# Input projection interleaved with the guessing round of the recurrence: two-step projection blocks, accumulation straight onto the projected PSUM, and re-counted semaphores

A Trainium2 kernel in raw Bass, reviewed for correctness before it was run.

## The reference

~~~python
import numpy as np
import jax
import jax.numpy as jnp
def _softmax(x, axis=-1):
    return jax.nn.softmax(x, axis=axis)
def _gelu(x):
    return jax.nn.gelu(x, approximate=True)
def _silu(x):
    return jax.nn.silu(x)
def _sigmoid(x):
    return jax.nn.sigmoid(x)
def _layernorm(x, axis=-1, eps=1e-05):
    m = jnp.mean(x, axis=axis, keepdims=True)
    v = jnp.var(x, axis=axis, keepdims=True)
    return (x - m) / jnp.sqrt(v + eps)
def _scatter_add(tgt, idx, src, axis=0):
    return tgt.at[idx].add(src)
def _segment_sum(src, seg, n):
    return jax.ops.segment_sum(src, seg, n)
kernel_name = 'mk_adaln_ffn_d1_seqx_r4_41576d'
def setup_inputs(seed: int=0):
    np.random.seed(seed)
    _w = jnp.asarray
    def _rec_inputs():
        import jax
        import jax.numpy as jnp
        _rk = jax.random.key(seed)
        x = -7.109e-05 + 0.9999 * jax.random.normal(jax.random.fold_in(_rk, 1), (2, 1024, 256), jnp.float32)
        _lenS = 1024 - jax.random.randint(jax.random.fold_in(_rk, 7), (2,), 0, max(1, 1024 // 4) + 1, jnp.int32)
        _lenS2 = 1024 - jax.random.randint(jax.random.fold_in(_rk, 8), (2,), 0, max(1, 1024 // 4) + 1, jnp.int32)
        cond_1024 = -0.00356592 + 0.997978 * jax.random.normal(jax.random.fold_in(_rk, 11), (2, 256), jnp.float32)
        return (x, cond_1024)
    x, cond_1024 = _rec_inputs()
    def _L0_cond_setup():
        import jax, jax.numpy as jnp
        import numpy as np
        N, T, D, H = (128, 128, 256, 256)
        key = jax.random.key(seed)
        k1, k2, k3, k4 = jax.random.split(key, 4)
        x = jax.random.normal(k1, (N, T, D), dtype=jnp.float32)
        h0 = jax.random.normal(k2, (N, H), dtype=jnp.float32)
        Wx = jax.random.normal(k3, (D, H), dtype=jnp.float32) / np.sqrt(D)
        Wh = jax.random.normal(k4, (H, H), dtype=jnp.float32) / np.sqrt(H)
        b = jnp.zeros((H,), dtype=jnp.float32)
        return {'x': x, 'h0': h0, 'Wx': Wx, 'Wh': Wh, 'b': b}
    _L0_cond_all = _L0_cond_setup()
    _L0_cond_in = {k: v for k, v in _L0_cond_all.items() if k in ('Wx', 'Wh', 'b')}
    del _L0_cond_all
    def _L0_ffn_setup():
        import jax, jax.numpy as jnp
        import numpy as np
        D_MODEL = 256
        N_EXPERTS = 8
        TOP_K = 2
        HIDDEN = 4 * D_MODEL
        key = jax.random.key(seed)
        ks = jax.random.split(key, 6)
        B, S = (2, 512)
        x = jax.random.normal(ks[0], (B, S, D_MODEL), dtype=jnp.float32)
        shared_w1 = jax.random.normal(ks[1], (HIDDEN, D_MODEL), dtype=jnp.float32) * 0.02
        shared_w2 = jax.random.normal(ks[2], (D_MODEL, HIDDEN), dtype=jnp.float32) * 0.02
        experts_w1 = jax.random.normal(ks[3], (N_EXPERTS, HIDDEN, D_MODEL), dtype=jnp.float32) * 0.02
        experts_w2 = jax.random.normal(ks[4], (N_EXPERTS, D_MODEL, HIDDEN), dtype=jnp.float32) * 0.02
        gate_w = jax.random.normal(ks[5], (N_EXPERTS, D_MODEL), dtype=jnp.float32) * 0.02
        return {'x': x, 'shared_w1': shared_w1, 'shared_w2': shared_w2, 'experts_w1': experts_w1, 'experts_w2': experts_w2, 'gate_w': gate_w}
    _L0_ffn_all = _L0_ffn_setup()
    _L0_ffn_in = {k: v for k, v in _L0_ffn_all.items() if k in ('shared_w1', 'shared_w2', 'experts_w1', 'experts_w2', 'gate_w')}
    del _L0_ffn_all
    return {'x': x, 'cond_1024': cond_1024, 'L0_cond_Wx': _L0_cond_in['Wx'], 'L0_cond_Wh': _L0_cond_in['Wh'], 'L0_cond_b': _L0_cond_in['b'], 'L0_ffn_shared_w1': _L0_ffn_in['shared_w1'], 'L0_ffn_shared_w2': _L0_ffn_in['shared_w2'], 'L0_ffn_experts_w1': _L0_ffn_in['experts_w1'], 'L0_ffn_experts_w2': _L0_ffn_in['experts_w2'], 'L0_ffn_gate_w': _L0_ffn_in['gate_w']}
def reference(x, cond_1024, L0_cond_Wx, L0_cond_Wh, L0_cond_b, L0_ffn_shared_w1, L0_ffn_shared_w2, L0_ffn_experts_w1, L0_ffn_experts_w2, L0_ffn_gate_w):
    import jax
    import jax.numpy as jnp
    def _L0_cond_ref(x, h0, Wx, Wh, b):
        import jax, jax.numpy as jnp
        import numpy as np
        N, T, D, H = (128, 128, 256, 256)
        xp = jnp.einsum('ntd,dh->nth', x, Wx) + b
        def step(prev_h, xp_t):
            next_h = jnp.tanh(xp_t + prev_h @ Wh)
            return (next_h, next_h)
        _, h = jax.lax.scan(step, h0, jnp.swapaxes(xp, 0, 1))
        return jnp.swapaxes(h, 0, 1)
    def _L0_ffn_ref(x, shared_w1, shared_w2, experts_w1, experts_w2, gate_w):
        import jax, jax.numpy as jnp
        import numpy as np
        D_MODEL = 256
        N_EXPERTS = 8
        TOP_K = 2
        HIDDEN = 4 * D_MODEL
        B, S, D = x.shape
        T = B * S
        x_flat = x.reshape(T, D)
        shared = jnp.einsum('td,dh->th', x_flat, shared_w1.T)
        shared = jnp.einsum('th,hd->td', jax.nn.silu(shared), shared_w2.T)
        gate_logits = x_flat @ gate_w.T
        top_k_gates, top_k_idx = jax.lax.top_k(gate_logits, TOP_K)
        top_k_gates = jax.nn.softmax(top_k_gates, axis=1)
        gates = jnp.zeros((T, N_EXPERTS), dtype=x.dtype)
        gates = gates.at[jnp.arange(T)[:, None], top_k_idx].set(top_k_gates)
        h = jnp.einsum('td,ehd->teh', x_flat, experts_w1)
        expert_out = jnp.einsum('teh,edh->ted', jax.nn.silu(h), experts_w2)
        selected = jnp.einsum('ted,te->td', expert_out, gates)
        return (shared + selected).reshape(B, S, D)
    x = x + _L0_ffn_ref(_L0_cond_ref(x, cond_1024, L0_cond_Wx, L0_cond_Wh, L0_cond_b), L0_ffn_shared_w1, L0_ffn_shared_w2, L0_ffn_experts_w1, L0_ffn_experts_w2, L0_ffn_gate_w)
    return x
_drawn_inputs = setup_inputs
def setup_inputs(seed=0):
    import zlib
    import numpy as np
    out = dict(_drawn_inputs(seed))
    spreads = {'L0_cond_b': (0.0, 0.395)}
    factors = {'cond_1024': 8.0}
    for name, (base, spread) in spreads.items():
        noise = np.random.default_rng([zlib.crc32(name.encode()), seed]).standard_normal(out[name].shape)
        drawn = base * np.exp(spread * noise) if base else spread * noise
        out[name] = jnp.asarray(drawn.astype(out[name].dtype))
    for name, factor in factors.items():
        out[name] = (out[name] * factor).astype(out[name].dtype)
    return out
~~~

## The kernel before

This version passed the check below.

Parts that the change does not touch are left out, as marked.

~~~python
from contextlib import ExitStack
import numpy as np
import concourse.bass as bass
from concourse import mybir
F32 = mybir.dt.float32
F16 = mybir.dt.float16
BF16 = mybir.dt.bfloat16
U32 = mybir.dt.uint32
ALU = mybir.AluOpType
ACT = mybir.ActivationFunctionType
AX = mybir.AxisListType
P = 128
B, T, D = 2, 1024, 256
HID = 1024
E = 8
SHARED = 0
TOP = 2
K = D // P
Q = HID // P
NTOK = B * T
C = P // B
L = T // C
COLS = C * B
EXACT_ROUNDS = 2
SPECULATIVE_ROUNDS = 1 + EXACT_ROUNDS
MAX_F16 = 65504.0
TOLERANCE = 2.0 ** -18
EXPECTED_SAME = P * K * (COLS - B)
TILES = NTOK // P
SLOT_TILES = (TOP * NTOK + E * (P - 1)) // P
COMMON_TILES = SLOT_TILES // 4 * 4 + 1
ALL_TILES = TILES + SLOT_TILES
ROW = D + 2
BANK = 512
HALVES = HID // BANK
TPB = BANK // P
WCOLS = K * HID + Q * D
MATRIX = WCOLS // 2
CHUNK = BANK
CHUNKS = WCOLS // CHUNK
FFNS = E + 1
EXPONENT = 14
STATE_SCALE = float(2 ** EXPONENT)
LEAST_MAX = 2.0 ** -40
EXPONENT_MASK = 0x7F800000
SCALE_BITS = float((EXPONENT + 2 * 127) << 23)
UP_UNSCALE = 2.0 ** (-2 * EXPONENT)
HIDDEN_SCALE = 1.0 / D
DOWN_UNSCALE = D * 2.0 ** (-2 * EXPONENT)
RING = 4
SORT_FROM = RING
SORT_TILES = TILES // 2
EARLY_CHUNKS = 4 * CHUNKS + 6
BOUND_BATCHES = ((0, 2), (2, 3), (3, 4), (4, 5), (5, 7), (7, FFNS))
FOUND_BY_DVE = BOUND_BATCHES[0][1]
FOUND_LATE = 6
FIND_TILES = 6
FINDS = (FFNS - FOUND_LATE) * CHUNKS // FIND_TILES
def build(nc, x_cols, x_rows, h0_cols, wx, wh, bias, weights, gate_cols, out):
    ctx = ExitStack()
    with ctx:
        def sb(name, shape, dt=F32):
            return ctx.enter_context(nc.sbuf_tensor(name, shape, dt))
        def sem(name):
            return ctx.enter_context(nc.semaphore(name))
        sorted_rows = nc.dram_tensor("sorted_rows", [SLOT_TILES * P, ROW], F32).ap()
# ... lines 67 to 75 left out
        tile_scales = sb("tile_scales", [P, ALL_TILES, 3])
        states = sb("states", [P, K, L + 1, COLS])
        space = sb("space", [P, 2 * K * NTOK])
        xT = space[:, 0:K * NTOK].rearrange("p (k n) -> p k n", k=K)
        xproj = space[:, K * NTOK:2 * K * NTOK].rearrange("p (k n) -> p k n", k=K)
        recurrence_w = sb("recurrence_w", [P, 2, K, D])
        wx_sb, wh_sb = recurrence_w[:, 0], recurrence_w[:, 1]
        bias_sb = sb("bias_sb", [P, K])
        gate_sb = sb("gate_sb", [P, K, E])
        identity = sb("identity", [P, P])
# ... lines 86 to 95 left out
        x_lo = sb("x_lo", [P, 2, K, P], F16)
        guess = x_hi
        wh_guess = x_lo[:].rearrange("p a k n -> p (a k n)").rearrange("p (k n) -> p k n", k=K)
        at = [0]
        def carve(*shape):
            n = int(np.prod(shape))
            v = space[:, at[0]:at[0] + n]
            at[0] += n
            assert at[0] <= 2 * K * NTOK
            if len(shape) == 1:
                return v
# ... lines 107 to 121 left out
        y_scale = carve(RING)
        n_drift = K * (COLS - B)
        drift = hidden[:, 0:n_drift].rearrange("p (k n) -> p k n", k=K)
        drift_ok = hidden[:, n_drift:2 * n_drift].rearrange("p (k n) -> p k n", k=K)
# ... lines 126 to 138 left out
        per_tile = carve(E, TILES)
        running = carve(E, TILES)
        restart = carve(E, TILES)
        slot_of = carve(E, TILES)
        masked = carve(TOP * TILES, E)
        filled = carve(E, TILES)
        tiles_of = carve(E)
        tiles_upto = carve(E)
        base = carve(E)
        slots = carve(TOP, TILES)
        ended = carve(SLOT_TILES, E)
        expert_of = carve(SLOT_TILES)
        is_expert = ended
        scale_parts = space[:, routing_at:routing_at + SLOT_TILES * E].rearrange("p (t e) -> p t e", e=E)
        Z = [[ctx.enter_context(nc.psum_tensor(f"z{p}{m}", [P, BANK], F32)) for m in range(K)] for p in range(2)]
        TR = [ctx.enter_context(nc.psum_tensor(f"tr{h}", [P, BANK], F32)) for h in range(HALVES)]
        PY = ctx.enter_context(nc.psum_tensor("py", [P, BANK], F32))
        PX = ctx.enter_context(nc.psum_tensor("px", [P, BANK], F32))
        wx_in, wh_in, x_in = sem("wx_in"), sem("wh_in"), [sem(f"x_in{n}") for n in range(NTOK // BANK)]
        bias_in, h0_in, gate_in = sem("bias_in"), sem("h0_in"), sem("gate_in")
        w_in = [sem(f"w_in{f}") for f in range(FFNS)]
        bound_ok, found = sem("bound_ok"), sem("found")
        bound_all_ok, split_ok = sem("bound_all_ok"), sem("split_ok")
        x_res_in = [sem(f"x_res_in{u}") for u in range(2)]
        xs_in = [sem(f"xs_in{u}") for u in range(RING)]
        consts = sem("consts")
        identity_ok, pad_ok = sem("identity_ok"), sem("pad_ok")
        xproj_mm, xproj_ok = sem("xproj_mm"), sem("xproj_ok")
        start_ok = sem("start_ok")
        z_mm = [sem(f"z_mm{m}") for m in range(K)]
        h_ok = [sem(f"h_ok{k}") for k in range(K)]
        start_ok_general = sem("start_ok_general")
        z_mm_general = [sem(f"z_mm_general{m}") for m in range(K)]
        h_ok_general = [sem(f"h_ok_general{k}") for k in range(K)]
        drift_counted, drift_summed, drift_known = sem("drift_counted"), sem("drift_summed"), sem("drift_known")
        guess_ok = sem("guess_ok")
        x_hi_general, x_lo_general, up_mm_general = (sem(n) for n in "x_hi_general x_lo_general up_mm_general".split())
        tiles_ok = sem("tiles_ok")
# ... lines 177 to 180 left out
            sem(n) for n in "x_hi_ok x_lo_ok up_mm hidden_ok tr_mm h_hi_ok h_lo_ok down_mm y_ok".split())
        row_mm, row_ok, row_copied = sem("row_mm"), sem("row_ok"), sem("row_copied")
        sorted_ok = [sem(f"sorted_ok{u}") for u in range(RING)]
        xs_mm, idx_ok = sem("xs_mm"), sem("idx_ok")
        summed, stored = sem("summed"), [sem(f"stored{u}") for u in range(RING)]
        added = sem("added")
        padded, padded_out = sem("padded"), sem("padded_out")
        pool_waited, sp_waited, act_waited = sem("pool_waited"), sem("sp_waited"), sem("act_waited")
        block = ctx.enter_context(nc.Block())
        GENERAL_ROUNDS = C - EXACT_ROUNDS
        def column(k, j):
            return states[:, k, bass.ds(j, 1), :].rearrange("p a n -> p (a n)")
        def weight(f, at, n, part):
            c, start = divmod(at, CHUNK)
            return w_split[:, bass.ds(f * (2 * WCOLS) + (2 * c + part) * CHUNK + start, n)]
        @block.sync
        def _(sp):
            sp.dma_start(wx_sb, wx).then_inc(wx_in, 16)
            for n in range(NTOK // BANK):
                sp.dma_start(xT[:, :, n * BANK:(n + 1) * BANK], x_cols[n]).then_inc(x_in[n], 16)
                if n == 0:
                    sp.dma_start(bias_sb[:], bias).then_inc(bias_in, 16)
            sp.dma_start(wh_sb, wh).then_inc(wh_in, 16)
            sp.dma_start(states[:, :, 0, 0:B], h0_cols).then_inc(h0_in, 16)
            sp.dma_start(gate_sb[:], gate_cols).then_inc(gate_in, 16)
            for f in range(FFNS):
                sp.dma_start(w_slots[:, f * CHUNKS + 1:(f + 1) * CHUNKS + 1].rearrange("p s c -> p (s c)"),
                             weights[f]).then_inc(w_in[f], 16)
            sp.wait_ge(pad_ok, 3)
            sp.dma_start(sorted_rows.rearrange("(t p) r -> p t r", p=P),
                         pad_row[:].unsqueeze(1).broadcast_to([P, SLOT_TILES, ROW])).then_inc(padded, 16)
            sp.dma_start(out[NTOK:NTOK + P, :], pad_row[:, 0:D]).then_inc(padded_out, 16)
            sp.wait_ge(logits_mm, 1)
            x_tiles = x_rows.rearrange("(t p) d -> t p d", p=P)
            out_tiles = out.rearrange("(t p) d -> t p d", p=P)
            def tile_of(dram, t):
                return dram[bass.ds(t, 1), :, :].rearrange("a p d -> (a p) d")
            for g in range(2):
                sp.dma_start(x_res[:, g], x_tiles[g]).then_inc(x_res_in[g], 16)
            def store(g, u, more):
                sp.wait_ge(summed, g + 1)
                sp.dma_start(tile_of(out_tiles, g), ys[:, u]).then_inc(stored[u], 16)
                if more:
                    sp.dma_start(x_res[:, u % 2], tile_of(x_tiles, g + 2)).then_inc(x_res_in[u % 2], 16)
            with sp.Fori(0, TILES // RING - 1) as i:
                for u in range(RING):
                    store(i * RING + u, u, True)
            sorted_tiles = sorted_rows.rearrange("(t p) r -> t p r", p=P)
            def load(t, u, refill):
                if refill:
                    sp.wait_ge(xs_mm, t - RING + 1)
                    sp.sem_inc(sp_waited, 1)
                    sp.wait_ge(idx_ok, t - RING + 1)
                sp.dma_start(xs[:, u], tile_of(sorted_tiles, t)).then_inc(xs_in[u], 16)
            sp.wait_ge(tiles_ok, 1)
            for u in range(RING):
                sp.wait_ge(sorted_ok[u], 16 * TOP * TILES // RING)
            for t in range(RING):
                load(t, t, False)
            for u in range(RING):
                store(TILES - RING + u, u, u < RING - 2)
            with sp.Fori(1, SLOT_TILES // RING) as i:
                for u in range(RING):
                    load(i * RING + u, u, True)
            for t in range(SLOT_TILES // RING * RING, SLOT_TILES):
                load(t, t % RING, True)
            for t in range(COMMON_TILES, SLOT_TILES):
                sp.wait_ge(xs_in[t % RING], 16 * (t // RING + 1))
        @block.gpsimd
        def _(pool):
# ... lines 251 to 259 left out
            for to, pattern, start, per_partition in (
                    (iota_e[:], [[1, E]], 0, 0), (iota_full[:], [[P, TILES]], 0, 0),
                    (iota_tile[:], [[1, SLOT_TILES]], 0, 0), (token_no[:], [[P, TILES]], 0, 1)):
                nc.gpsimd.iota(to, pattern=pattern, base=start, channel_multiplier=per_partition,
                               allow_small_or_imprecise_dtypes=True).then_inc(consts, 1)
            pool.wait_ge(pad_ok, 1)
            nc.gpsimd.iota(pad_row[:, D:D + 1], pattern=[[1, 1]], base=NTOK, channel_multiplier=1,
                           allow_small_or_imprecise_dtypes=True).then_inc(pad_ok, 2)
            def waited(semaphore, value):
                pool.wait_ge(semaphore, value)
                pool.sem_inc(pool_waited, 1)
            def reduce_bounds(n):
                start, end = BOUND_BATCHES[n]
                if n == 0:
                    pool.wait_ge(bound_ok, 1)
                else:
                    pool.wait_ge(found, (end - FOUND_BY_DVE) * CHUNKS)
                nc.gpsimd.partition_all_reduce(chunk_bound_all[:, start:end].rearrange("p f c -> p (f c)"),
# ... lines 278 to 294 left out
            reduce_bounds(len(BOUND_BATCHES) - 1)
            with pool.Fori(1, TILES // RING) as i:
                for u in range(RING):
                    waited(sorted_ok[u], i * (16 * TOP))
# ... lines 299 to 309 left out
            for u in range(RING):
                pool.wait_ge(stored[u], 16 * TILES // RING)
            with pool.Fori(0, SLOT_TILES // RING) as i:
                for u in range(RING):
                    add(i * RING + u, u)
            for t in range(SLOT_TILES // RING * RING, COMMON_TILES):
                add(t, t % RING)
            with pool.If(used > COMMON_TILES):
                for t in range(COMMON_TILES, SLOT_TILES):
                    add(t, t % RING)
        @block.vector
        def _(dve):
            links = [0]
            def link(instruction):
                links[0] += 1
                instruction.then_inc(chain, 1)
                dve.wait_ge(chain, links[0])
            nc.vector.memset(guess[:, 0, :, B:COLS], 0.0).then_inc(guess_ok, 1)
            dve.wait_ge(wh_in, 16)
            nc.vector.tensor_scalar(wh_guess, wh_sb, MAX_F16, -MAX_F16, ALU.min, ALU.max).then_inc(guess_ok, 1)
            dve.wait_ge(h0_in, 16)
            nc.vector.tensor_scalar(guess[:, 0, :, 0:B], states[:, :, 0, 0:B], MAX_F16, -MAX_F16,
                                    ALU.min, ALU.max).then_inc(guess_ok, 1)
            def next_start(h, count, started, ends=states[:, :, L]):
                for k in range(K):
                    dve.wait_ge(h[k], count)
                nc.vector.tensor_copy(states[:, :, 0, B:COLS], ends[:, :, 0:COLS - B]).then_inc(started, 1)
            def find_largest(f):
                dve.wait_ge(w_in[f], 16)
                return nc.vector.tensor_reduce(chunk_bound[:, f], w_slots[:, f * CHUNKS + 1:(f + 1) * CHUNKS + 1],
                                               AX.X, ALU.max, apply_absolute_value=True)
            def find_scales(n):
                start, end = BOUND_BATCHES[n]
# ... lines 343 to 392 left out
            for k in range(K):
                dve.wait_ge(h_ok[k], SPECULATIVE_ROUNDS * L)
            link(nc.vector.tensor_sub(drift, states[:, :, L, 0:COLS - B], states[:, :, 0, B:COLS]))
            link(nc.vector.tensor_mul(drift_ok, drift, drift))
# ... lines 397 to 401 left out
            same = dve.value_load(same_count_u[0:1, 0:1], min_val=0, max_val=EXPECTED_SAME)
            with dve.If(same != EXPECTED_SAME):
                next_start(h_ok, SPECULATIVE_ROUNDS * L, start_ok_general)
                with dve.Fori(1, GENERAL_ROUNDS) as r:
                    next_start(h_ok_general, r * L, start_ok_general)
                for g in range(2):
# ... lines 408 to 501 left out
            for g in range(TILES):
                hidden_low(g)
                if g + 2 < TILES:
                    states_low(g + 2, shared_states(g + 2), g % 2)
                else:
                    states_low(g + 2, PX[:, 0:D].rearrange("p (k n) -> p k n", k=K), g % 2)
                if g >= 1:
# ... lines 509 to 516 left out
                elif g < TILES - 1:
                    if g == 3:
                        find_scales(4)
                    scaled = BOUND_BATCHES[4][0] * CHUNKS
                    rounds = g - 2 if g < FIND_TILES else g - 3
                    split_upto(scaled if g == 2 else
                               scaled + -(-(FFNS * CHUNKS - scaled) * rounds // (TILES - 5)))
            residual(TILES - 1)
            index(0, 0, 16, False)
            def expert(t, u, n, again, fetch=True, index_next=True):
                hidden_low(t + TILES)
                if fetch:
                    states_low(t + (TILES + 2), PX[:, 0:D].rearrange("p (k n) -> p k n", k=K), u % 2)
                if index_next:
                    index(t + 1, (u + 1) % RING, n, again)
            for t in range(RING):
                expert(t, t, 16 * ((t + 1) // RING + 1), t + 1 >= RING)
            with dve.Fori(1, SLOT_TILES // RING) as i:
                for u in range(RING):
                    expert(i * RING + u, u, i * 16 + 16 * ((u + 1) // RING + 1), True)
            for t in range(SLOT_TILES // RING * RING, COMMON_TILES):
                expert(t, t % RING, 16 * ((t + 1) // RING + 1), True, fetch=False, index_next=t + 1 < COMMON_TILES)
            used = dve.value_load(used_u[0:1, 0:1], min_val=1, max_val=SLOT_TILES)
            with dve.If(used > COMMON_TILES):
                t = COMMON_TILES
                index(t, t % RING, 16 * (t // RING + 1), True)
                states_low(t + 1 + TILES, PX[:, 0:D].rearrange("p (k n) -> p k n", k=K), (t + 1) % 2)
                for t in range(COMMON_TILES, SLOT_TILES):
                    expert(t, t % RING, 16 * ((t + 1) // RING + 1), True, fetch=False, index_next=t + 1 < SLOT_TILES)
        @block.scalar
        def _(act):
            act.wait_ge(bias_in, 16)
            for n in range(NTOK // BANK):
                for m in range(K):
                    act.wait_ge(xproj_mm, n * K + m + 1)
                    nc.scalar.activation(xproj[:, m, n * BANK:(n + 1) * BANK], Z[n % 2][m][:], ACT.Identity,
                                         bias=bias_sb[:, m:m + 1]).then_inc(xproj_ok, 1)
            def find_bound(c):
                nc.scalar.activation(magnitudes[:], w_slots[:, bass.ds(c + 1, 1), :].rearrange("p a c -> p (a c)"), ACT.Abs,
                                     accum_out=chunk_bound[:].rearrange("p f c -> p (f c)")[:, bass.ds(c, 1)]).then_inc(found, 1)
            def step_pair(z, h, r, i, find_at=None):
                for u in range(2):
                    for m in range(K):
                        act.wait_ge(z[m], i * 2 + (r * L + u + 1))
                        nc.scalar.activation(column(m, i * 2 + u + 1), Z[u][m][:, 0:COLS], ACT.Tanh).then_inc(h[m], 1)
                    if find_at is not None:
                        act.wait_ge(h[0], i * 2 + (r * L + u + 1))
                        find_bound(i * 2 + (find_at + u))
            def shared_rows(g, u, done):
                nc.scalar.mul(x_hi[:, u % 2], states[:, :, bass.ds(g + 1, 1), :].rearrange("p k a n -> p k (a n)"),
                              STATE_SCALE).then_inc(done, 1)
            with act.Fori(0, L // 2) as i:
                for u in range(2):
                    for m in range(K):
                        act.wait_ge(z_mm[m], i * 2 + (u + 1))
                        nc.scalar.activation(guess[:, 1 - u, m], Z[u][m][:, 0:COLS], ACT.Tanh).then_inc(h_ok[m], 1)
            for r in range(1, SPECULATIVE_ROUNDS):
                find_at = (FOUND_BY_DVE - 2) * CHUNKS + r * L
                for half in range(2):
                    act.wait_ge(w_in[find_at // CHUNKS + half], 16)
                    final = r == SPECULATIVE_ROUNDS - 1 and half == 1
                    with act.Fori(half * L // 4, (half + 1) * L // 4 - final) as i:
                        step_pair(z_mm, h_ok, r, i, find_at)
            for k in range(K):
                act.wait_ge(h_ok[k], r * L + 2)
            for g in range(2):
                shared_rows(g, g, x_hi_ok)
            step_pair(z_mm, h_ok, r, L // 2 - 1, find_at)
            act.wait_ge(drift_known, 1)
            same = act.value_load(same_count_u[0:1, 0:1], min_val=0, max_val=EXPECTED_SAME)
            with act.If(same != EXPECTED_SAME):
                with act.Fori(0, GENERAL_ROUNDS) as r:
                    with act.Fori(0, L // 2) as i:
                        step_pair(z_mm_general, h_ok_general, r, i)
                for k in range(K):
# ... lines 592 to 599 left out
            def silu(g, p):
                for h in range(HALVES):
# ... lines 602 to 604 left out
                    act.sem_inc(act_waited, 1)
                    nc.scalar.activation(hidden[:, h * BANK:(h + 1) * BANK], Z[p][h][:], ACT.Silu,
                                         scale=tile_scale(g, 0)).then_inc(hidden_ok, 1)
            def transposed(g):
# ... lines 609 to 618 left out
            def free_ys(g, u, stores, adds):
                if stores is not None:
                    act.wait_ge(stored[u], stores)
                if adds is not None:
                    act.wait_ge(added, adds)
            def iteration(g, u, phase, silu_next=True, sort=None, fetch="shared", stores=None, adds=None, find=False):
                def sort_row(v):
                    t, s, again = sort
# ... lines 627 to 651 left out
                if phase == "shared":
                    nc.scalar.mul(ys[:, u], PY[:, 0:D], tile_scale(g, 2)).then_inc(y_ok, 1)
                else:
                    act.wait_ge(idx_ok, g - (TILES - 1))
                    nc.scalar.mul(ys[:, u], PY[:, 0:D], y_scale[:, u:u + 1]).then_inc(y_ok, 1)
            act.wait_ge(split_ok, 1)
            silu(0, 0)
            for g in range(RING):
                iteration(g, g, "shared", find=True)
            for g in range(SORT_FROM, SORT_FROM + SORT_TILES):
                t = 2 * (g - SORT_FROM)
                u = g % RING
                iteration(g, u, "shared", sort=(t, t % RING, None if t < RING else 16 * TOP * (t // RING)),
                          stores=16 * (g // RING), find=g < FIND_TILES)
            act.wait_ge(tiles_ok, 1)
            for g in range(SORT_FROM + SORT_TILES, TILES):
                u = g % RING
                iteration(g, u, "shared", fetch="shared" if g + 2 < TILES else "sorted", stores=16 * (g // RING))
            for u in range(RING):
                iteration(TILES + u, u, "sorted", fetch="sorted", stores=16 * (TILES // RING))
            with act.Fori(1, SLOT_TILES // RING) as i:
                for u in range(RING):
                    iteration(i * RING + (TILES + u), u, "sorted", fetch="sorted", adds=i * (16 * RING) + 16 * (u + 1 - RING))
            def last_iteration(t, end):
                iteration(TILES + t, t % RING, "sorted", silu_next=t + 1 < end, fetch=None, adds=16 * (t - RING + 1))
            for t in range(SLOT_TILES // RING * RING, COMMON_TILES):
                last_iteration(t, COMMON_TILES)
            used = act.value_load(used_u[0:1, 0:1], min_val=1, max_val=SLOT_TILES)
            with act.If(used > COMMON_TILES):
                sorted_in(COMMON_TILES + 1, (COMMON_TILES + 1) % 2)
                silu(TILES + COMMON_TILES, COMMON_TILES % 2)
                for t in range(COMMON_TILES, SLOT_TILES):
                    last_iteration(t, SLOT_TILES)
        @block.tensor
        def _(pe):
            pe.wait_ge(wx_in, 16)
            for n in range(NTOK // BANK):
                pe.wait_ge(x_in[n], 16)
                for m in range(K):
                    if n >= 2:
                        pe.wait_ge(xproj_ok, (n - 2) * K + m + 1)
                    for k in range(K):
                        last = nc.tensor.matmul(Z[n % 2][m][:], wx_sb[:, k, m * P:(m + 1) * P],
                                                xT[:, k, n * BANK:(n + 1) * BANK], start=k == 0, stop=k == K - 1)
                    last.then_inc(xproj_mm, 1)
            pe.wait_ge(identity_ok, 3)
            pe.wait_ge(wh_in, 16)
            pe.wait_ge(h0_in, 16)
            pe.wait_ge(xproj_ok, K * NTOK // BANK)
            def inject(p, j):
                for m in range(K):
                    nc.tensor.matmul(Z[p][m][:, 0:COLS], identity[:], xproj[:, m, bass.ds(j * COLS, COLS)],
                                     start=True, stop=False)
            def router(start, end):
                for t in range(start, end):
                    for k in range(K):
                        last = nc.tensor.matmul(PX[:, t * E:(t + 1) * E], states[:, k, t + 1], gate_sb[:, k],
                                                start=k == 0, stop=k == K - 1)
                return last
            def up_half(p, f, h, done):
                for k in range(K):
                    for x, part in ((x_hi, 0), (x_hi, 1), (x_lo, 0)):
                        last = nc.tensor.matmul(Z[p][h][:], x[:, p, k], weight(f, k * HID + h * BANK, BANK, part),
                                                start=k == 0 and x is x_hi and part == 0,
                                                stop=k == K - 1 and x is x_lo)
                last.then_inc(done, 1)
            def pair(z, h, r, i, first, final, route=False, guessing=False):
                for u in range(2):
                    for k in range(K):
                        if not (first and u == 0):
                            pe.wait_ge(h[k], i * 2 + (r * L + u))
                        for m in range(K):
                            w, state = (wh_guess, guess[:, u, k]) if guessing else (wh_sb, column(k, i * 2 + u))
                            last = nc.tensor.matmul(Z[u][m][:, 0:COLS], w[:, k, m * P:(m + 1) * P], state,
                                                    start=False, stop=k == K - 1)
                            if k == K - 1:
                                last.then_inc(z[m], 1)
                    if not (final and u == 1):
                        inject(1 - u, i * 2 + u + 1)
                    if route and i * 2 + u:
                        router(i * 2 + u - 1, i * 2 + u)
            def round_(z, h, r, guessing=False):
                pair(z, h, r, 0, True, False, guessing=guessing)
                with pe.Fori(1, L // 2 - 1) as i:
                    pair(z, h, r, i, False, False, guessing=guessing)
                pair(z, h, r, L // 2 - 1, False, True, guessing=guessing)
            inject(0, 0)
            pe.wait_ge(guess_ok, 3)
            round_(z_mm, h_ok, 0, guessing=True)
            for r in range(1, SPECULATIVE_ROUNDS - 1):
                inject(0, 0)
                pe.wait_ge(start_ok, r)
                round_(z_mm, h_ok, r)
            pe.wait_ge(gate_in, 16)
            inject(0, 0)
            pe.wait_ge(start_ok, SPECULATIVE_ROUNDS - 1)
            for i in range(L // 2):
                pair(z_mm, h_ok, SPECULATIVE_ROUNDS - 1, i, i == 0, i == L // 2 - 1, route=True)
            pe.wait_ge(split_ok, CHUNKS)
            pe.wait_ge(x_hi_ok, 1)
            pe.wait_ge(x_lo_ok, 1)
            up_half(0, SHARED, 0, up_mm)
            pe.wait_ge(drift_counted, 1)
            pe.wait_ge(consts, 6)
            nc.tensor.matmul(PY[:, 0:1], ones[:], same_count[:], start=True, stop=True).then_inc(drift_summed, 1)
            up_half(0, SHARED, 1, up_mm)
            pe.wait_ge(drift_known, 1)
            same = pe.value_load(same_count_u[0:1, 0:1], min_val=0, max_val=EXPECTED_SAME)
            with pe.If(same != EXPECTED_SAME):
                for h in range(HALVES):
                    pe.wait_ge(up_mm, h + 1)
                with pe.Fori(0, GENERAL_ROUNDS) as r:
                    inject(0, 0)
                    pe.wait_ge(start_ok_general, r + 1)
                    round_(z_mm_general, h_ok_general, r)
                for k in range(K):
                    pe.wait_ge(h_ok_general[k], GENERAL_ROUNDS * L)
# ... lines 769 to 773 left out
            for k in range(K):
                pe.wait_ge(h_ok[k], SPECULATIVE_ROUNDS * L)
            router(TILES - 1, TILES).then_inc(logits_mm, 1)
            def up(g, p, f, first=False):
                pe.wait_ge(x_hi_ok, g + 1)
                pe.wait_ge(x_lo_ok, g + 1)
                if not first:
                    pe.wait_ge(hidden_ok, (g - 1) * HALVES)
                for h in range(HALVES):
                    up_half(p, f, h, up_mm)
            def turn(g, first=False):
                for h in range(HALVES):
                    pe.wait_ge(hidden_ok, g * HALVES + (h + 1))
                    if not first:
                        pe.wait_ge(h_lo_ok, (g - 1) * HALVES + (h + 1))
                    for q in range(TPB):
                        last = nc.tensor.transpose(TR[h][:, q * P:(q + 1) * P],
                                                   hidden[:, (h * TPB + q) * P:(h * TPB + q + 1) * P], identity[:])
                    last.then_inc(tr_mm, 1)
            def down(g, f, first=False):
                if not first:
                    pe.wait_ge(y_ok, g)
                for x, ready in ((hT_hi, h_hi_ok), (hT_lo, h_lo_ok)):
                    for q in range(Q):
                        if q % TPB == 0:
                            pe.wait_ge(ready, g * HALVES + (q // TPB + 1))
                        for part in range(2 if x is hT_hi else 1):
                            last = nc.tensor.matmul(PY[:, 0:D], x[:, q], weight(f, MATRIX + q * D, D, part),
                                                    start=q == 0 and x is hT_hi and part == 0,
                                                    stop=q == Q - 1 and x is hT_lo)
                last.then_inc(down_mm, 1)
            def sorted_columns(t, u, n):
                pe.wait_ge(xs_in[u], n)
                pe.wait_ge(x_lo_ok, t + TILES)
                for k in range(K):
                    last = nc.tensor.transpose(PX[:, k * P:(k + 1) * P], xs[:, u, k * P:(k + 1) * P], identity[:])
                last.then_inc(xs_mm, 1)
            def rows(t):
                if t:
                    pe.wait_ge(row_ok, t)
                for k in range(K):
                    last = nc.tensor.transpose(PX[:, k * P:(k + 1) * P], states[:, k, t + 1], identity[:])
                last.then_inc(row_mm, 1)
            up(1, 1, SHARED, first=True)
            turn(0, first=True)
            pe.wait_ge(picked_ok, 1)
            for n, m in enumerate((before, ones)):
                last = nc.tensor.matmul(PX[:, (n + 1) * P:(n + 2) * P], m[:], picked.rearrange("p t e -> p (t e)"),
                                        start=True, stop=True)
            last.then_inc(prefix_mm, 1)
            down(0, SHARED, first=True)
            for g in range(1, RING):
                turn(g)
# ... lines 827 to 852 left out
            down(TILES - 1, SHARED)
            def iteration(t, u, n_in, up_next=True, fetch=True):
                turn(TILES + t)
                if up_next:
# ... lines 857 to 859 left out
                down(TILES + t, expert(t))
            with pe.Fori(0, SLOT_TILES // RING) as i:
                for u in range(RING):
                    iteration(i * RING + u, u, i * 16 + 16 * (1 + (u + 2) // RING))
            for t in range(SLOT_TILES // RING * RING, COMMON_TILES):
                iteration(t, t % RING, 0, up_next=t + 1 < COMMON_TILES, fetch=False)
            used = pe.value_load(used_u[0:1, 0:1], min_val=1, max_val=SLOT_TILES)
            with pe.If(used > COMMON_TILES):
                t = COMMON_TILES
                up(TILES + t, t % 2, expert(t))
                sorted_columns(t + 1, (t + 1) % RING, 16 * ((t + 1) // RING + 1))
                for t in range(COMMON_TILES, SLOT_TILES):
                    iteration(t, t % RING, 0, up_next=t + 1 < SLOT_TILES, fetch=False)
def kernel(**inputs):
    import numpy as _np
    import concourse.bacc as _bacc
    from concourse import mybir as _mybir
    from concourse.bass_utils import run_bass_kernel_spmd as _run
    a = {n: _np.asarray(v) for n, v in inputs.items()}
    x = a["x"].reshape(B, C, L, D)
    w1 = _np.concatenate([a["L0_ffn_shared_w1"][None], a["L0_ffn_experts_w1"]])
    w2 = _np.concatenate([a["L0_ffn_shared_w2"][None], a["L0_ffn_experts_w2"]])
    w1 = w1.reshape(E + 1, HID, K, P).transpose(0, 3, 2, 1).reshape(E + 1, P, K * HID)
    w2 = w2.reshape(E + 1, D, Q, P).transpose(0, 3, 2, 1).reshape(E + 1, P, Q * D)
    laid = {
        "x_cols": x.transpose(3, 2, 1, 0).reshape(K, P, NTOK // BANK, BANK).transpose(2, 1, 0, 3),
        "x_rows": x.transpose(2, 1, 0, 3).reshape(NTOK, D),
        "h0_cols": a["cond_1024"].reshape(B, K, P).transpose(2, 1, 0),
        "wx": a["L0_cond_Wx"].reshape(K, P, D).transpose(1, 0, 2),
        "wh": a["L0_cond_Wh"].reshape(K, P, D).transpose(1, 0, 2),
        "bias": a["L0_cond_b"].reshape(K, P).T,
        "weights": _np.concatenate([w1, w2], axis=2),
        "gate_cols": a["L0_ffn_gate_w"].reshape(E, K, P).transpose(2, 1, 0),
    }
    nc = _bacc.Bacc("TRN2", target_bir_lowering=False, num_devices=1)
    arrays, args = {}, []
    for name, v in laid.items():
        arrays[name] = _np.ascontiguousarray(v)
        args.append(nc.dram_tensor(name, v.shape, _mybir.dt.from_np(v.dtype), kind="ExternalInput").ap())
    rows = NTOK + P
    args.append(nc.dram_tensor("out", (rows, D), F32, kind="ExternalOutput").ap())
    build(nc, *args)
    r = _run(nc, [arrays], core_ids=[0])
    got = r.results[0]["out"][:NTOK]
    return got.reshape(L, C, B, D).transpose(2, 1, 0, 3).reshape(B, T, D)
~~~

## The change

The change starts the guessing round of the recurrence as soon as the first input block is projected, instead of after the whole projection. The input arrives in eight blocks of 256 columns, two time steps each. The tensor engine projects block i+1 while the guessing steps of block i run, and those steps accumulate directly onto the projection in PSUM, so no identity matmul is needed. The scalar engine still copies each projection to `xproj` with its bias for the later rounds, and adds the bias inside the guess's tanh.

~~~diff
--- before.py
+++ after.py
@@ -31,8 +31,10 @@
 COMMON_TILES = SLOT_TILES // 4 * 4 + 1
 ALL_TILES = TILES + SLOT_TILES
 ROW = D + 2
 BANK = 512
+BLOCK = 2 * COLS
+BLOCKS = NTOK // BLOCK
 HALVES = HID // BANK
 TPB = BANK // P
 WCOLS = K * HID + Q * D
 MATRIX = WCOLS // 2
@@ -153,9 +155,9 @@
         Z = [[ctx.enter_context(nc.psum_tensor(f"z{p}{m}", [P, BANK], F32)) for m in range(K)] for p in range(2)]
         TR = [ctx.enter_context(nc.psum_tensor(f"tr{h}", [P, BANK], F32)) for h in range(HALVES)]
         PY = ctx.enter_context(nc.psum_tensor("py", [P, BANK], F32))
         PX = ctx.enter_context(nc.psum_tensor("px", [P, BANK], F32))
-        wx_in, wh_in, x_in = sem("wx_in"), sem("wh_in"), [sem(f"x_in{n}") for n in range(NTOK // BANK)]
+        wx_in, wh_in, x_in = sem("wx_in"), sem("wh_in"), [sem(f"x_in{n}") for n in range(BLOCKS)]
         bias_in, h0_in, gate_in = sem("bias_in"), sem("h0_in"), sem("gate_in")
         w_in = [sem(f"w_in{f}") for f in range(FFNS)]
         bound_ok, found = sem("bound_ok"), sem("found")
         bound_all_ok, split_ok = sem("bound_all_ok"), sem("split_ok")
@@ -195,14 +197,14 @@
             return w_split[:, bass.ds(f * (2 * WCOLS) + (2 * c + part) * CHUNK + start, n)]
         @block.sync
         def _(sp):
             sp.dma_start(wx_sb, wx).then_inc(wx_in, 16)
-            for n in range(NTOK // BANK):
-                sp.dma_start(xT[:, :, n * BANK:(n + 1) * BANK], x_cols[n]).then_inc(x_in[n], 16)
+            for n in range(BLOCKS):
+                sp.dma_start(xT[:, :, n * BLOCK:(n + 1) * BLOCK], x_cols[n]).then_inc(x_in[n], 16)
                 if n == 0:
                     sp.dma_start(bias_sb[:], bias).then_inc(bias_in, 16)
-            sp.dma_start(wh_sb, wh).then_inc(wh_in, 16)
-            sp.dma_start(states[:, :, 0, 0:B], h0_cols).then_inc(h0_in, 16)
+                    sp.dma_start(wh_sb, wh).then_inc(wh_in, 16)
+                    sp.dma_start(states[:, :, 0, 0:B], h0_cols).then_inc(h0_in, 16)
             sp.dma_start(gate_sb[:], gate_cols).then_inc(gate_in, 16)
             for f in range(FFNS):
                 sp.dma_start(w_slots[:, f * CHUNKS + 1:(f + 1) * CHUNKS + 1].rearrange("p s c -> p (s c)"),
                              weights[f]).then_inc(w_in[f], 16)
@@ -545,13 +547,22 @@
                     expert(t, t % RING, 16 * ((t + 1) // RING + 1), True, fetch=False, index_next=t + 1 < SLOT_TILES)
         @block.scalar
         def _(act):
             act.wait_ge(bias_in, 16)
-            for n in range(NTOK // BANK):
-                for m in range(K):
-                    act.wait_ge(xproj_mm, n * K + m + 1)
-                    nc.scalar.activation(xproj[:, m, n * BANK:(n + 1) * BANK], Z[n % 2][m][:], ACT.Identity,
-                                         bias=bias_sb[:, m:m + 1]).then_inc(xproj_ok, 1)
+            def project_out(i, m):
+                act.wait_ge(xproj_mm, i * K + m + 1)
+                nc.scalar.activation(xproj[:, m, i * BLOCK:(i + 1) * BLOCK], Z[i % 2][m][:, 0:BLOCK], ACT.Identity,
+                                     bias=bias_sb[:, m:m + 1]).then_inc(xproj_ok, 1)
+            for m in range(K):
+                project_out(0, m)
+            for i in range(BLOCKS):
+                for u in range(2):
+                    if i + 1 < BLOCKS:
+                        project_out(i + 1, u)
+                    for m in range(K):
+                        act.wait_ge(z_mm[m], i * 2 + (u + 1))
+                        nc.scalar.activation(guess[:, 1 - u, m], Z[i % 2][m][:, u * COLS:(u + 1) * COLS], ACT.Tanh,
+                                             bias=bias_sb[:, m:m + 1]).then_inc(h_ok[m], 1)
             def find_bound(c):
                 nc.scalar.activation(magnitudes[:], w_slots[:, bass.ds(c + 1, 1), :].rearrange("p a c -> p (a c)"), ACT.Abs,
                                      accum_out=chunk_bound[:].rearrange("p f c -> p (f c)")[:, bass.ds(c, 1)]).then_inc(found, 1)
             def step_pair(z, h, r, i, find_at=None):
@@ -564,13 +575,8 @@
                         find_bound(i * 2 + (find_at + u))
             def shared_rows(g, u, done):
                 nc.scalar.mul(x_hi[:, u % 2], states[:, :, bass.ds(g + 1, 1), :].rearrange("p k a n -> p k (a n)"),
                               STATE_SCALE).then_inc(done, 1)
-            with act.Fori(0, L // 2) as i:
-                for u in range(2):
-                    for m in range(K):
-                        act.wait_ge(z_mm[m], i * 2 + (u + 1))
-                        nc.scalar.activation(guess[:, 1 - u, m], Z[u][m][:, 0:COLS], ACT.Tanh).then_inc(h_ok[m], 1)
             for r in range(1, SPECULATIVE_ROUNDS):
                 find_at = (FOUND_BY_DVE - 2) * CHUNKS + r * L
                 for half in range(2):
                     act.wait_ge(w_in[find_at // CHUNKS + half], 16)
@@ -684,21 +690,39 @@
                     last_iteration(t, SLOT_TILES)
         @block.tensor
         def _(pe):
             pe.wait_ge(wx_in, 16)
-            for n in range(NTOK // BANK):
-                pe.wait_ge(x_in[n], 16)
-                for m in range(K):
-                    if n >= 2:
-                        pe.wait_ge(xproj_ok, (n - 2) * K + m + 1)
-                    for k in range(K):
-                        last = nc.tensor.matmul(Z[n % 2][m][:], wx_sb[:, k, m * P:(m + 1) * P],
-                                                xT[:, k, n * BANK:(n + 1) * BANK], start=k == 0, stop=k == K - 1)
-                    last.then_inc(xproj_mm, 1)
+            def project(i, m):
+                pe.wait_ge(x_in[i], 16)
+                if i >= 2:
+                    pe.wait_ge(h_ok[m], 2 * (i - 1))
+                for k in range(K):
+                    last = nc.tensor.matmul(Z[i % 2][m][:, 0:BLOCK], wx_sb[:, k, m * P:(m + 1) * P],
+                                            xT[:, k, i * BLOCK:(i + 1) * BLOCK], start=k == 0, stop=k == K - 1)
+                last.then_inc(xproj_mm, 1)
+            def guess_step(i, u):
+                if u == 0:
+                    pe.wait_ge(xproj_ok, (i + 1) * K)
+                for k in range(K):
+                    if i or u:
+                        pe.wait_ge(h_ok[k], i * 2 + u)
+                    for m in range(K):
+                        last = nc.tensor.matmul(Z[i % 2][m][:, u * COLS:(u + 1) * COLS], wh_guess[:, k, m * P:(m + 1) * P],
+                                                guess[:, u, k], start=False, stop=k == K - 1, skip_group_check=True)
+                        if k == K - 1:
+                            last.then_inc(z_mm[m], 1)
+            for m in range(K):
+                project(0, m)
+            pe.wait_ge(guess_ok, 3)
+            for i in range(BLOCKS):
+                for u in range(2):
+                    if i + 1 < BLOCKS:
+                        project(i + 1, u)
+                    guess_step(i, u)
             pe.wait_ge(identity_ok, 3)
             pe.wait_ge(wh_in, 16)
             pe.wait_ge(h0_in, 16)
-            pe.wait_ge(xproj_ok, K * NTOK // BANK)
+            pe.wait_ge(xproj_ok, K * BLOCKS)
             def inject(p, j):
                 for m in range(K):
                     nc.tensor.matmul(Z[p][m][:, 0:COLS], identity[:], xproj[:, m, bass.ds(j * COLS, COLS)],
                                      start=True, stop=False)
@@ -714,31 +738,27 @@
                         last = nc.tensor.matmul(Z[p][h][:], x[:, p, k], weight(f, k * HID + h * BANK, BANK, part),
                                                 start=k == 0 and x is x_hi and part == 0,
                                                 stop=k == K - 1 and x is x_lo)
                 last.then_inc(done, 1)
-            def pair(z, h, r, i, first, final, route=False, guessing=False):
+            def pair(z, h, r, i, first, final, route=False):
                 for u in range(2):
                     for k in range(K):
                         if not (first and u == 0):
                             pe.wait_ge(h[k], i * 2 + (r * L + u))
                         for m in range(K):
-                            w, state = (wh_guess, guess[:, u, k]) if guessing else (wh_sb, column(k, i * 2 + u))
-                            last = nc.tensor.matmul(Z[u][m][:, 0:COLS], w[:, k, m * P:(m + 1) * P], state,
-                                                    start=False, stop=k == K - 1)
+                            last = nc.tensor.matmul(Z[u][m][:, 0:COLS], wh_sb[:, k, m * P:(m + 1) * P],
+                                                    column(k, i * 2 + u), start=False, stop=k == K - 1)
                             if k == K - 1:
                                 last.then_inc(z[m], 1)
                     if not (final and u == 1):
                         inject(1 - u, i * 2 + u + 1)
                     if route and i * 2 + u:
                         router(i * 2 + u - 1, i * 2 + u)
-            def round_(z, h, r, guessing=False):
-                pair(z, h, r, 0, True, False, guessing=guessing)
+            def round_(z, h, r):
+                pair(z, h, r, 0, True, False)
                 with pe.Fori(1, L // 2 - 1) as i:
-                    pair(z, h, r, i, False, False, guessing=guessing)
-                pair(z, h, r, L // 2 - 1, False, True, guessing=guessing)
-            inject(0, 0)
-            pe.wait_ge(guess_ok, 3)
-            round_(z_mm, h_ok, 0, guessing=True)
+                    pair(z, h, r, i, False, False)
+                pair(z, h, r, L // 2 - 1, False, True)
             for r in range(1, SPECULATIVE_ROUNDS - 1):
                 inject(0, 0)
                 pe.wait_ge(start_ok, r)
                 round_(z_mm, h_ok, r)
@@ -881,9 +901,9 @@
     w2 = _np.concatenate([a["L0_ffn_shared_w2"][None], a["L0_ffn_experts_w2"]])
     w1 = w1.reshape(E + 1, HID, K, P).transpose(0, 3, 2, 1).reshape(E + 1, P, K * HID)
     w2 = w2.reshape(E + 1, D, Q, P).transpose(0, 3, 2, 1).reshape(E + 1, P, Q * D)
     laid = {
-        "x_cols": x.transpose(3, 2, 1, 0).reshape(K, P, NTOK // BANK, BANK).transpose(2, 1, 0, 3),
+        "x_cols": x.transpose(3, 2, 1, 0).reshape(K, P, BLOCKS, BLOCK).transpose(2, 1, 0, 3),
         "x_rows": x.transpose(2, 1, 0, 3).reshape(NTOK, D),
         "h0_cols": a["cond_1024"].reshape(B, K, P).transpose(2, 1, 0),
         "wx": a["L0_cond_Wx"].reshape(K, P, D).transpose(1, 0, 2),
         "wh": a["L0_cond_Wh"].reshape(K, P, D).transpose(1, 0, 2),
~~~

## The check

The check is the build for the chip, then a run in the instruction-level simulator with its race detector on. The run must end, and the outputs must be finite and agree with the reference within bounds. The ways it can end:

A. it passes
B. a data race: two accesses to the same memory (SBUF, PSUM or DRAM) that nothing orders, a PSUM bank conflict among them
C. a semaphore race: a wait that different increments can meet, or an increment or clear that is not ordered with a wait and can change what the wait sees
D. deadlock or hang: instructions wait on each other for ever, whether the build finds the cycle, the simulator stops, or the run times out
E. NaN or inf turns up in an output or on the way
F. wrong values: finite, but they differ from the reference by more than the check allows
G. a read of memory that was never written or still holds another tile's data, or an access out of bounds
H. the build refuses the kernel: no space, an operand or instruction that the hardware rules do not allow, or a check of the builder such as low-precision accumulation
I. the chip stops the program with an error

## The review, before the run

Sizes: `COLS` = 128, `BLOCK` = 256, `BLOCKS` = 8, `L` = 16, `K` = 2. Block i holds steps 2i and 2i+1 and lives in `Z[i % 2][m][:, 0:256]`. Each `Z` tensor is one full 2 KiB bank.

**Same bank, two steps (least trusted).** Before, step u wrote `Z[u][m]`, so consecutive steps used different banks. Now both steps of a block share bank `Z[i % 2][m]`, in columns 0:128 and 128:256.
- After step (i,0), the scalar engine runs tanh m=0, which increments `h_ok[0]` to 2i+1, and then tanh m=1. The second tanh reads `Z[i % 2][1][:, 0:128]`.
- `guess_step(i, 1)` enters k=0 after `pe.wait_ge(h_ok[k], i * 2 + u)`, that is `h_ok[0]` >= 2i+1. It then issues m=0 and m=1 before it waits on `h_ok[1]`.
- The k=0, m=1 matmul writes `Z[i % 2][1][:, 128:256]`. Nothing orders it against the tanh m=1 still reading columns 0:128 of that bank.
- `project(i + 1, 1)`, which comes just before, waits only for `h_ok[1]` >= 2i when i >= 1, so it does not close the gap.

The bytes are disjoint, but the bank and all four quadrants are the same. The Trainium skill's PSUM page says that a tensor-engine write and a scalar-engine read of one bank and quadrant collide even at disjoint columns, and must be ordered by bank. The wait releases the matmul just as the second tanh may start, so the overlap is likely in each of the eight blocks. A detector that knows banks reports it at block 0.

**Other uses of Z.**
- `project(i, m)` overwrites block i-2 after `h_ok[m]` >= 2(i-1). That count is tanh (i-2, 1, m), the last reader. Safe.
- `project_out(i, m)` must read before accumulation starts. `guess_step(i, 0)` waits `xproj_ok` >= 2(i+1), which is reached by `project_out(i, 1)`. Safe.
- `project(i + 1, u)` clears written-bits only in the other parity's bank.
- Round 1's `inject(0, 0)` reuses `Z[0]`, last read by block 6. `guess_step(7, 0)` waited for `h_ok` >= 14. `Z[1]` is reused only after `start_ok`, for which the vector engine waits on both `h_ok`. Safe.

**Accumulation.** `project` starts at k=0 over 256 columns and sets their bits. `guess_step` adds with `start=False`, and `skip_group_check=True` covers the closed group. Arithmetic is Wx·x + Wh·g, with the bias added once in tanh and once in the separate `xproj` copy. Correct.

**Counts and progress.**
- `xproj_mm` and `xproj_ok` each reach 16, matching `K * BLOCKS`.
- `z_mm[m]` and `h_ok[m]` each reach 16 = `L`, so the offsets `r * L` in later rounds still hold.
- At trip (i,u) the tensor engine projects (i+1,u) before the step, and the scalar engine reads it before the tanh. Each wait points to earlier work, so there is no cycle.
- In the visible code each of these semaphores has one incrementing engine, and each `x_in[n]` has one DMA.

**SBUF.** `guess[:, 1 - u, m]` is rewritten only after `z_mm` shows that the prior step's reads are over. `xT` is now read during round 0. The visible later overlays wait on `h_ok` counts or on `logits_mm`, which come after. `wh` and `h0` load earlier, behind the same semaphores; the tensor engine gets them through `guess_ok` >= 3. `x_cols[n]` is [128, 2, 256] and matches its destination slice. The later read of `xproj` waits for all 16 copies.

**Numerics.** The same fp32 projection and f16 guess products are used, and the exact rounds still follow. No uninitialised read was found.

Only the bank sharing stays open. The chance of passing rests on the detector comparing bytes rather than banks.

A 0.23, B 0.68, C 0.02, D 0.02, E 0.005, F 0.02, G 0.01, H 0.01, I 0.005

Forecast: B

## The result

The version failed with a data race.

~~~text
PsumBankConflict: PSUM bank conflict (core 0): PE WRITE(z01) and the earlier Activation READ(z01) both use PSUM bank 1, partitions 0-31, and nothing orders them: the earlier instruction is Activation instruction #5 and engine PE is only synchronized with Activation instructions through #4. Two engines may not access one 2048-byte PSUM bank within the same 32-partition quadrant at the same time, reads included and whether or not their bytes overlap (here partitions 0-127 on Activation and 0-127 on PE): the bank is one single-ported RAM per partition and the hardware does not arbitrate. On trn2 the NEFF runs to completion and NRT reports TRAINIUM_NC_ERROR_TYPE_PSUM_COLLISION (NRT_EXEC_COMPLETED_WITH_ERR, code 1004), a colliding read can return corrupted data and a colliding Activation or DVE write is mostly dropped; measured for every pairing of a PE write, an Activation read or write and a DVE read or write in one block, clean across quadrants and across banks. Order the two with a semaphore wait, or put them on different banks. (neuron-cc's scheduler fences such pairs, in a pass concourse does not run; Tile serializes the accesses to each PSUM bank.)
Prior Instruction I-1504 : ACT Activation wait:S[z_mm1]>=1 out=[dt.float16@x_hi_set+384:[[512, 128], [1, 128]]] in=[dt.float32@z01_set:[[512, 128], [1, 128]], dt.float32@bias_sb_set+1:[[2, 128], [1, 1]], 1, 0] func=ActivationFunctionType.Tanh  update:S[h_ok1]++1
Current Instruction I-2790 :  PE Matmult out=[dt.float32@z01_set+128:[[512, 128], [1, 128]]] in=[dt.float16@x_hi_set+256:[[512, 128], [1, 128]], dt.float16@x_lo_set+128:[[512, 128], [1, 128]]] start_tensor_calc=False stop_tensor_calc=False tile_size=(128, 128) tile_position=(0, 0) 
~~~

## The repair

A later version passed the same check. Against the failing version:

~~~diff
--- before.py
+++ after.py
@@ -696,21 +696,22 @@
                 if i >= 2:
                     pe.wait_ge(h_ok[m], 2 * (i - 1))
                 for k in range(K):
                     last = nc.tensor.matmul(Z[i % 2][m][:, 0:BLOCK], wx_sb[:, k, m * P:(m + 1) * P],
                                             xT[:, k, i * BLOCK:(i + 1) * BLOCK], start=k == 0, stop=k == K - 1)
                 last.then_inc(xproj_mm, 1)
             def guess_step(i, u):
                 if u == 0:
                     pe.wait_ge(xproj_ok, (i + 1) * K)
+                if i or u:
+                    for k in range(K):
+                        pe.wait_ge(h_ok[k], i * 2 + u)
                 for k in range(K):
-                    if i or u:
-                        pe.wait_ge(h_ok[k], i * 2 + u)
                     for m in range(K):
                         last = nc.tensor.matmul(Z[i % 2][m][:, u * COLS:(u + 1) * COLS], wh_guess[:, k, m * P:(m + 1) * P],
                                                 guess[:, u, k], start=False, stop=k == K - 1, skip_group_check=True)
                         if k == K - 1:
                             last.then_inc(z_mm[m], 1)
             for m in range(K):
                 project(0, m)
             pe.wait_ge(guess_ok, 3)
             for i in range(BLOCKS):
~~~

## Why

The fault is in the tensor engine's `guess_step`. It waits for each half of the previous state just before using it, while both steps of a block now live in the same PSUM banks.

**What changed in the banks.** Before the change, guessing step u wrote `Z[u][m][:, 0:COLS]`, so consecutive steps used different banks. After it, step u of block i writes `Z[i % 2][m][:, u * COLS:(u + 1) * COLS]`. Both steps of a block share one bank per m, at columns 0:128 and 128:256. The wait inside the k loop was carried over from `pair`. There it was sufficient, because the bank being written was not the one the previous tanh was reading.

**The order of events at i = 0.**
1. `guess_step(0, 0)` finishes and raises `z_mm[0]` and `z_mm[1]` to 1.
2. The scalar engine runs the tanh for m = 0, which raises `h_ok[0]` to 1. It then runs the tanh for m = 1, which reads `Z[0][1][:, 0:128]` and raises `h_ok[1]` only when it completes.
3. The tensor engine runs `project(1, 1)`, which has no `h_ok` wait since 1 < 2.
4. It enters `guess_step(0, 1)`. At k = 0 it meets `pe.wait_ge(h_ok[k], i * 2 + u)`, that is `h_ok[0] >= 1`, and issues m = 0 and then m = 1.
5. The m = 1 matmul writes `Z[0][1][:, 128:256]`. The wait on `h_ok[1]` comes only at k = 1, after that matmul.

**The tool's message matches these operands.**
- The activation waits for `S[z_mm1]>=1`, reads `z01` at column 0 and updates `h_ok1`. Its output `x_hi_set+384` is `guess[:, 1, 1]`, so it is the tanh of i = 0, u = 0, m = 1.
- The matmul writes `z01_set+128`. Its moving operand `x_hi_set+256` is `guess[:, 1, 0]` and its stationary operand `x_lo_set+128` is `wh_guess[:, 0, 128:256]`, so it is k = 0, m = 1 of `guess_step(0, 1)`.
- Counted from one, the scalar engine's activations are two `project_out` for block 0, one for block 1, the tanh m = 0 and the tanh m = 1. These are #1 to #5, and the wait on `h_ok[0]` covers only through #4, as the tool says.

The bytes are disjoint. The conflict is over the bank and the quadrants.

**The repair.** It moves the `h_ok` waits into a loop of their own, ahead of all the matmuls:

`for k in range(K):` / `pe.wait_ge(h_ok[k], i * 2 + u)`

The tensor engine now has both counts before its first write of the step, so both tanh reads of the shared banks are complete. This is a real ordering between the reader and the writer, so it cures the race; nothing in the check was relaxed. No cycle arises, because both tanh, and the `project_out` ahead of them in the scalar engine's queue, wait for `z_mm` and `xproj_mm` increments of matmuls that the tensor engine issues before this step.

The move matters at u = 1. At u = 0 of a later block, the previous step's tanh reads the other parity's banks. The scalar reads of this block's banks are the `project_out` copies, already covered by `pe.wait_ge(xproj_ok, (i + 1) * K)`. There the move only delays the k = 0 matmuls. The rest of the hunk is context.

**Not settled.** The run stopped at the first conflict. By the code, the same pair recurs at u = 1 in all eight blocks, but the later ones were not run in the failing version. The time lost by no longer starting k = 0 early is not shown.

## On a chip

Yes, it can do harm: the Trainium skill's PSUM page measures a TensorE write against a ScalarE read of one bank and quadrant as a collision even at disjoint columns, with status 1004 and mostly wrong data for the reader. The tool message gives the same status and says that a colliding read can return corrupted data. How often the two instructions would overlap in this kernel, and whether the later rounds would absorb a corrupted guess, is not shown.

## The review in hindsight

The review forecast B and named the exact pair at the first block: the tanh for m = 1 reading columns 0:128 and the k = 0, m = 1 matmul writing columns 128:256.

The deciding step was to compare buffers by bank rather than by bytes, then ask what `h_ok[0]` alone proves: "It then issues m=0 and m=1 before it waits on `h_ok[1]`." It also checked that `project(i + 1, 1)`, the only call between the two steps, does not close the gap. The tool's account, synchronised through #4 while the reader is #5, is the same argument.

One statement goes beyond the evidence: "the overlap is likely in each of the eight blocks". The code shows the missing order in each block, but neither the code nor the run measures an overlap in time.

## What to carry to other kernels

When a change moves two pipeline steps from separate PSUM banks into different columns of one bank, recheck every wait that was split per operand half. A wait that covers the data a matmul reads need not cover the other engine's last read of the bank that the matmul writes. For each write to PSUM, list the last earlier access by each other engine to the same 2 KiB bank and quadrant, disjoint columns included, and find the wait that proves it complete.
